# A change to a kernel

A Trainium2 kernel in raw Bass. Each change is traced through the code before it is run; then its result is given, and at the end why.

## The inputs

The reference program's inputs, by name, type and shape:

~~~text
x: float32 [32, 256, 128]
adj: float32 [32, 256, 256]
L0_gnn_W: float32 [128, 128]
L0_gnn_a: float32 [256, 1]
L1_gnn_w_se: float32 [3, 128]
L1_gnn_b_se: float32 [3]
L1_gnn_conv1_w: float32 [128, 128, 1]
L1_gnn_bn1_g: float32 [128]
L1_gnn_bn1_b: float32 [128]
L1_gnn_bn1_m: float32 [128]
L1_gnn_bn1_v: float32 [128]
L1_gnn_conv2_w: float32 [128, 128, 17]
L1_gnn_bn2_g: float32 [128]
L1_gnn_bn2_b: float32 [128]
L1_gnn_bn2_m: float32 [128]
L1_gnn_bn2_v: float32 [128]
L1_gnn_w_msg: float32 [128, 128]
L1_gnn_b_msg: float32 [128]
L1_gnn_w_ih: float32 [384, 256]
L1_gnn_b_ih: float32 [384]
L1_gnn_w_hh: float32 [384, 128]
L1_gnn_b_hh: float32 [384]
~~~

## The kernel

This version passes the check below. Parts that the changes do not touch are left out, as marked.

~~~python
import numpy as np
import concourse.bass as bass
from concourse import mybir
from contextlib import ExitStack
F32 = mybir.dt.float32
F32R = mybir.dt.float32r
BF16 = mybir.dt.bfloat16
I32 = mybir.dt.int32
ALU = mybir.AluOpType
ACT = mybir.ActivationFunctionType
AX = mybir.AxisListType
B, N, D = 32, 256, 128
PAIRS = B // 2
TAPS = 17
PAD = TAPS // 2
HALF = N // 2 + PAD
GATES = 3
S3 = 3
EPS = 1e-5
NEG = -9000000000000000.0
ALPHA = 0.2
RSQRT_SEED = 1597463007.0
FIRST_STEP, LAST_STEP = -2, PAIRS
LOOP_FROM, LOOP_TO = 2, PAIRS - 2
def kernel_body(nc, x, adj, W, a, w_se, b_se, conv1_w, bn1_g, bn1_b, bn1_m, bn1_v, conv2_w,
# ... lines 26 to 29 left out
    ROWS = [(w_se, 3), (bn1_g, 1), (bn1_b, 1), (bn1_m, 1), (bn1_v, 1), (bn2_g, 1), (bn2_b, 1),
            (bn2_m, 1), (bn2_v, 1), (b_ih, 3), (b_hh, 3)]
    C_SE, C_BN1, C_BN2, C_IH, C_HH = 0, 3, 7, 11, 14
    with ExitStack() as ctx:
        def sb(name, shape, dt=F32):
            return ctx.enter_context(nc.sbuf_tensor(name, shape, dt))
        def sem(name):
            return ctx.enter_context(nc.semaphore(name))
# ... lines 38 to 44 left out
        WT = sb("WT", [128, 128])
# ... lines 46 to 66 left out
        bnt = sb("bnt", [128, 2])
        bnscale = sb("bnscale", [128, 2])
        bnbias = sb("bnbias", [128, 2])
        gate_b = sb("gate_b", [128, 4])
# ... lines 71 to 127 left out
        diffL = sb("diffL", [128, 2, 2, HALF], F32R)
        xcu = sb("xcu", [128, 2 * N])
        ms = sb("ms", [128, 4, 132])
        msg = sb("msg", [128, 4, D])
# ... lines 132 to 140 left out
        affm = sb("affm", [128, 2, 2, N])
        nmpH = sb("nmpH", [128, 2 * N], F32R)
        nmpL = sb("nmpL", [128, 2 * N], F32R)
        xcp = sb("xcp", [128, 2 * N])
        hTb = sb("hTb", [128, 2 * N])
        xcH = sb("xcH", [128, 2 * N], F32R)
        xcL = sb("xcL", [128, 2 * N], F32R)
        tr = sb("tr", [128, 2 * N])
        tz = sb("tz", [128, 2 * N])
# ... lines 150 to 157 left out
        S = [ctx.enter_context(nc.psum_tensor(f"short{i}", [128, 512], F32)) for i in range(3)]
        P_conv2 = ctx.enter_context(nc.psum_tensor("P_conv2", [128, 512], F32))
        P_gate = [ctx.enter_context(nc.psum_tensor(f"P_gate{i}", [128, 512], F32)) for i in range(4)]
        P_r, P_z, P_ni, P_nh = P_gate
        P_hT = S[0]
        P_adjT = [S[1], S[2]]
        P_maskT = P_conv2[:, :].bitcast(BF16)
        P_c1 = P_nh
        P_ms = [P_ni, S[0]]
# ... lines 167 to 169 left out
        P_dist = [S[0], S[1]]
        P_odd = P_ni
        P_outT = S[2]
        P_nmp = S[0]
        rows_zero = sem("rows_zero")
        att_loaded = sem("att_loaded")
# ... lines 176 to 222 left out
        diffL_ready = sem("diffL_ready")
        odd_full = sem("odd_full")
        xcu_ready = sem("xcu_ready")
        ms_full = sem("ms_full")
        ms_ready = sem("ms_ready")
# ... lines 228 to 236 left out
        nmp_full = sem("nmp_full")
        nmpH_ready = sem("nmpH_ready")
        nmpL_ready = sem("nmpL_ready")
        conv2_full = sem("conv2_full")
        hTb_ready = sem("hTb_ready")
        xcp_ready = sem("xcp_ready")
        xcH_ready = sem("xcH_ready")
        xcL_ready = sem("xcL_ready")
        nh_full = sem("nh_full")
        nh_ready = sem("nh_ready")
# ... lines 247 to 265 left out
            def __init__(self, semaphore, per):
                self.sem, self.per = semaphore, per
            def start(self, pair):
                self.base, self.count = pair * self.per, 0
            def mark(self, ins):
                ins.then_inc(self.sem, 1)
                self.count += 1
                return self.base + self.count
            def end(self):
                assert self.count == self.per, (self.count, self.per)
        def steps(eng, body, prepare=None, loop_from=LOOP_FROM, loop_to=LOOP_TO):
            for s in range(FIRST_STEP, loop_from):
                body(s, s % 2, s // 2, s)
                if prepare and s == FIRST_STEP:
                    prepare()
            with eng.Fori(loop_from // 2, loop_to // 2) as i:
                for u in range(2):
                    body(2 * i + u, u, i, None)
            for s in range(loop_to, LAST_STEP + 1):
                body(s, s % 2, s // 2, s)
        def stages(at):
            if at is None:
                return True, True, True, True
            return (0 <= at + 2 < PAIRS, 0 <= at + 1 < PAIRS, 0 <= at < PAIRS, 0 <= at - 1 < PAIRS)
        def conv2_tap(k):
            return conv2_raw[:, :].rearrange("o (i k) -> o k i", k=TAPS)[:, k, :]
        CONV2_W = [conv2_tap(k) for k in range(TAPS)] + [conv2_sum[:, a, :] for a in range(TAPS // 2)]
        GROUPS = [(CONV2_W[k0:k0 + 4], w2H, w2L, k0) for k0 in range(0, len(CONV2_W), 4)]
# ... lines 294 to 296 left out
        PREP_BANKS = P_gate
        LAST_GROUPS = range(len(GROUPS) - len(PREP_BANKS), len(GROUPS))
        FIRST_GROUPS = range(0, LAST_GROUPS[0])
        SUM_GROUP = TAPS // 4
        PREP_STEP = -1
# ... lines 302 to 324 left out
            def step(s, u, half, at):
                if stages(at)[3]:
                    sp.wait_ge(x2_ready, s)
                    sp.dma_start(out_v[s - 1], x2[:, (u + 1) % 2]).then_inc(out_stored[(u + 1) % 2], 16)
                if at is None or 2 <= at + 3 < PAIRS:
                    sp.wait_ge(x1_ready, s + 2)
                    sp.dma_start(adj_sb[:, (u + 3) % 2], adj_v[s + 3]).then_inc(adj_loaded[(u + 3) % 2], 16)
                    sp.dma_start(x_sb[:, (u + 3) % 2], x_v[s + 3]).then_inc(x_loaded[(u + 3) % 2], 16)
# ... lines 333 to 336 left out
        def _(pool):
# ... lines 338 to 353 left out
            def step(s, u, half, at):
                front, mid, back, final = stages(at)
                p, q = s + 2, s + 1
                if final:
                    pool.wait_ge(ng_ready, s)
                    pool.tensor_tensor(hmn[:, :], hT[:, (u + 1) % 2, :], ng[:, :], ALU.subtract).then_inc(hmn_ready, 1)
                if back:
                    pool.wait_ge(c1_ready, s + 1)
                    pool.tensor_tensor(diff[:, :, 0, :], c1[:, :, 0, :], c1[:, :, 1, :], ALU.subtract)
                    pool.tensor_tensor(diff[:, :, 1, 0:HALF - 1], c1[:, :, 0, 1:HALF], c1[:, :, 1, 0:HALF - 1],
                                       ALU.subtract).then_inc(diff_ready, 1)
                    pool.wait_ge(feat_split, s + 1)
                    parts = feat[:, :, 0:12].rearrange("p t (a k) -> p t a k", a=2)[:, :, :, 0:S3]
# ... lines 367 to 369 left out
                    last.then_inc(feat_right, 1)
                if front:
                    chain0.start(p)
                    pool.wait_ge(seed0_ready, p + 1)
                    yy = seed0
                    for it in range(3):
# ... lines 376 to 383 left out
                        yy = rstd0
                    v = chain0.mark(pool.tensor_tensor(nr0[:, :], zeros[:, :], rstd0[:, :], ALU.subtract))
                    pool.wait_ge(chain0.sem, v)
                    pool.tensor_tensor(nmr0[:, :], nr0[:, :], mv0[:, :, 0], ALU.mult).then_inc(rstd0_ready, 1)
# ... lines 388 to 391 left out
                    pool.tensor_tensor(sprod[:, :, :], h0[:, :, :], wa[:, :, :], ALU.mult).then_inc(sprod_ready, 1)
                if front:
                    chainn.start(p)
                    pool.wait_ge(pexp_ready, p + 1)
                    v = chainn.mark(pool.tensor_tensor(pdiff[:, :], pexp[:, 0, :], pexp[:, 1, :], ALU.subtract))
                    chainn.end()
                    if mid:
# ... lines 399 to 407 left out
        def _(pe):
# ... lines 409 to 415 left out
            def prepare():
                pe.wait_ge(mid_loaded, 16 * (len(ROWS) + 4))
                pe.transpose(P_conv2[:, 0:128], conv1_raw[:, :], ident[:, :])
                pe.transpose(P_conv2[:, 128:256], msg_raw[:, :], ident[:, :])
                pe.transpose(P_conv2[:, 256:288], rows[:, :], ident[0:32, 0:32]).then_inc(prep_full, 1)
                prepare_back(FIRST_GROUPS)
            def prepare_back(groups):
                pe.wait_ge(back_loaded, 16 * 3)
                for g in groups:
                    if g == SUM_GROUP:
                        pe.wait_ge(sum_ready, 1)
                    if g >= len(PREP_BANKS):
                        pe.wait_ge(prep_dve, DVE0 + g - len(PREP_BANKS) + 1)
                    bank = PREP_BANKS[g % len(PREP_BANKS)]
                    for k, src in enumerate(GROUPS[g][0]):
                        last = pe.transpose(bank[:, 128 * k:128 * (k + 1)], src, ident[:, :])
                    last.then_inc(prep_full, 1)
            P_even = P_conv2[:, 0:N].rearrange("p (b n) -> p b n", b=2)
            P_next = P_conv2[:, N:2 * N].rearrange("p (b n) -> p b n", b=2)
            P_common = P_odd[:, 0:N].rearrange("p (b n) -> p b n", b=2)
            odd_src = (oddH[:, :, :], oddL[:, :, :])
            diff_src = [(diffH[:, :, c, :], diffL[:, :, c, :]) for c in range(2)]
            PARTS = [(TAPS + a if a < TAPS // 2 else TAPS - 1, odd_src, a, P_common) for a in range(TAPS // 2 + 1)]
            COMMON = len(PARTS)
            PARTS += [(2 * a, diff_src[0], a, P_even) for a in range(TAPS // 2 + 1)]
            PARTS += [(2 * a + 1, diff_src[1], a, P_next) for a in range(TAPS // 2)]
            def conv2(n0, n1):
                for n in range(n0, n1):
                    k, (high, low), a, result = PARTS[n]
                    first = n == 0 or PARTS[n - 1][3] is not result
                    end = n + 1 == len(PARTS) or PARTS[n + 1][3] is not result
                    for w, m in ((w2H, high), (w2H, low), (w2L, high)):
                        last = pe.matmul(result, w[:, k, :], m[:, :, a:a + N // 2], start=first and w is w2H and m is high,
                                         stop=end and w is w2L)
                    if n + 1 == COMMON:
                        last.then_inc(odd_full, 1)
                return last
            def passes(bank, wH, wL, mH, mL, start, stop):
                pe.matmul(bank, wH, mH, start=start, stop=False)
                pe.matmul(bank, wL, mH, start=False, stop=False)
                return pe.matmul(bank, wH, mL, start=False, stop=stop)
            def hidden(g, u):
                passes(P_gate[g][:, :], hhH[:, g, :], hhL[:, g, :], hTH[:, u, :], hTL[:, u, :], True, False)
            def gate(bank, g, source, mH, mL, start=False, stop=False):
                return passes(bank[:, :], ihH[:, 2 * g + source, :], ihL[:, 2 * g + source, :], mH, mL, start, stop)
            def step(s, u, half, at):
                front, mid, back, final = stages(at)
                q, uq = s + 1, (u + 1) % 2
                if back:
                    pe.wait_ge(h1_ready, s + 1)
                    if final:
                        pe.wait_ge(nmpL_ready, s)
                    for j in range(4):
                        last = pe.transpose(P_hT[:, 128 * j:128 * (j + 1)], h1[:, j, :], ident[:, :])
                    last.then_inc(hT_full, 1)
                if mid:
# ... lines 472 to 486 left out
                    if final:
                        pe.wait_ge(xcp_ready, s)
                    elif at == PREP_STEP:
                        pe.wait_ge(prep_dve, 2)
# ... lines 491 to 496 left out
                    last.then_inc(maskT_full, 1)
                if back:
                    if at == PREP_STEP + 1:
                        pe.wait_ge(prep_dve, DVE0 + len(GROUPS))
# ... lines 501 to 506 left out
                    pe.matmul(P_c1[:, :], w1H[:, :], hTL[:, u, :], start=False, stop=True).then_inc(c1_full, 1)
                    for i in range(2):
                        if i == 1:
                            pe.wait_ge(hT_whole, s + 1)
                        for j in range(2):
                            tok = slice(128 * (2 * i + j), 128 * (2 * i + j + 1))
                            last = passes(P_ms[i][:, 132 * j:132 * (j + 1)], hTH[:, u, tok], hTL[:, u, tok],
                                          w_msH[:, :], w_msL[:, :], True, True)
                        last.then_inc(ms_full, 1)
                    hidden(0, u)
                if mid:
                    pe.wait_ge(maskT_ready, q + 1)
                    pe.wait_ge(h0_ready, q + 1)
                    if at == PREP_STEP:
                        pe.wait_ge(prep_dve, DVE0 + len(FIRST_GROUPS))
                    for b in range(2):
                        n = 0
                        for hj in range(2):
                            for part in (h0H, h0L):
                                last = pe.matmul(P_zT[:, 256 * b:256 * (b + 1)], part[:, 2 * b + hj, :],
                                                 maskT[:, b, hj, :], start=(n == 0), stop=(n == 3))
                                n += 1
                    last.then_inc(zT_full, 1)
                if back:
                    pe.wait_ge(c1_ready, s + 1)
                    passes(P_nh[:, :], hhH[:, 2, :], hhL[:, 2, :], hTH[:, u, :], hTL[:, u, :],
                           True, True).then_inc(nh_full, 1)
                    pe.wait_ge(oddL_ready, s + 1)
                    pe.wait_ge(ms_ready, 2 * s + 1)
                    conv2(0, 2)
                    pe.wait_ge(feat_ready, s + 1)
                    for j in range(4):
                        last = pe.transpose(P_feat[:, 128 * j:128 * (j + 1)], feat[:, j, :], ident[:, :])
                    last.then_inc(feat_full, 1)
                    conv2(2, 3)
                if mid:
                    pe.wait_ge(zT_ready, q + 1)
                    pe.wait_ge(adjT_ready, 2 * q + 2)
                    for j in range(4):
                        last = pe.matmul(P_y[:, 128 * j:128 * (j + 1)], zT[:, j, :], W_sb[:, :],
                                         start=True, stop=True)
                    last.then_inc(y_full, 1)
                if at == PREP_STEP:
                    prepare_back(LAST_GROUPS)
                if back:
                    pe.wait_ge(lr_ready, s + 1)
                    r_v = rT[:, :, :].rearrange("k (b h) n -> k b (h n)", b=2)
                    for b in range(2):
                        for hm in range(2):
                            last = pe.matmul(P_dist[b][:, 256 * hm:256 * (hm + 1)], lT[:, 2 * b + hm, :],
                                             r_v[:, b, :], start=True, stop=True)
                        last.then_inc(dist_full, 1)
                    conv2(3, 6)
                if final:
                    pe.wait_ge(og_ready, s)
                    if mid:
                        pe.wait_ge(y_ready, q + 1)
                    o_v = og[:, :].rearrange("p (b c h) -> p b h c", b=2, h=2)
                    for b in range(2):
                        for h in range(2):
                            j = 2 * b + h
                            last = pe.transpose(P_outT[:, 128 * j:128 * (j + 1)], o_v[:, b, h, :], ident[:, :])
                    last.then_inc(outT_full, 1)
                if back:
                    conv2(6, COMMON)
                    pe.wait_ge(diffL_ready, s + 1)
                    conv2(COMMON, 18)
                    pe.wait_ge(msg_ready, s + 1)
                    pe.wait_ge(affm_ready, 2 * s + 2)
                    for b in range(2):
                        for hm in range(2):
                            last = pe.matmul(P_nmp[:, 256 * b:256 * (b + 1)], msg[:, 2 * b + hm, :],
                                             affm[:, b, hm, :], start=(hm == 0), stop=(hm == 1))
                    last.then_inc(nmp_full, 1)
                    conv2(18, len(PARTS)).then_inc(conv2_full, 1)
                    if mid:
                        pe.wait_ge(zT_ready, q + 1)
                    hidden(1, u)
                    pe.wait_ge(nmpL_ready, s + 1)
                    gate(P_r, 0, 1, nmpH[:, :], nmpL[:, :])
                    gate(P_z, 1, 1, nmpH[:, :], nmpL[:, :])
                    pe.wait_ge(xcu_ready, s + 1)
                    gate(P_ni, 2, 1, nmpH[:, :], nmpL[:, :], start=True)
                    pe.wait_ge(xcL_ready, s + 1)
                    gate(P_r, 0, 0, xcH[:, :], xcL[:, :], stop=True).then_inc(r_full, 1)
                    gate(P_z, 1, 0, xcH[:, :], xcL[:, :], stop=True).then_inc(z_full, 1)
                    gate(P_ni, 2, 0, xcH[:, :], xcL[:, :], stop=True).then_inc(ni_full, 1)
            steps(pe, step, prepare)
        @block.scalar
        def _(act):
            def copy(dst, src, scale=1.0):
                return act.activation(dst, src, ACT.Copy, scale=scale)
            act.wait_ge(prep_full, 1)
            copy(WT[:, :], S[0][:, 0:128]).then_inc(prep_act, 1)
# ... lines 601 to 604 left out
            def prepare():
                act.wait_ge(prep_full, 3)
                copy(w1H[:, :], P_conv2[:, 0:128])
                copy(w_msH[:, 0:D + S3], P_conv2[:, 128:256 + S3]).then_inc(prep_act, 1)
                prepare_back(FIRST_GROUPS)
            def prepare_back(groups):
                for g in groups:
                    sources, high, _, k0 = GROUPS[g]
                    bank = PREP_BANKS[g % len(PREP_BANKS)]
                    act.wait_ge(prep_full, FULL0 + g + 1)
                    if high is hhH:
                        copy(hhH[:, 0:2, :], bank[:, 0:256])
                        last = copy(hhH[:, 2, :], bank[:, 256:384], scale=0.5)
                    else:
                        last = copy(high[:, k0:k0 + len(sources), :], bank[:, 0:128 * len(sources)])
                    last.then_inc(prep_act, 1)
            def step(s, u, half, at):
                front, mid, back, final = stages(at)
                q, uq = s + 1, (u + 1) % 2
                if back:
                    act.wait_ge(hT_full, s + 1)
                    copy(hTH[:, u, :].rearrange("p (b c h) -> p b h c", b=2, h=2),
# ... lines 627 to 630 left out
                if mid:
                    act.wait_ge(maskT_full, q + 1)
                    copy(maskT[:, :, :, :], P_maskT).then_inc(maskT_ready, 1)
                if back:
                    act.wait_ge(c1_full, s + 1)
                    act.activation(c1[:, :, :, PAD // 2:PAD // 2 + N // 2].rearrange("p b h i -> p b i h"),
                                   P_c1[:, :].rearrange("p (b i h) -> p b i h", b=2, h=2), ACT.Relu,
                                   bias=bnbias[:, 0:1], scale=bnscale[:, 0:1]).then_inc(c1_ready, 1)
                    act.wait_ge(c1_ready, s + 1)
                    copy(oddH[:, :, :], c1[:, :, 1, :]).then_inc(oddH_ready, 1)
                if mid:
                    for b in range(2):
                        act.wait_ge(adjT_full, 2 * q + 1 + b)
                        copy(adjT[:, uq, b, :, :].rearrange("m hm (c hn) -> m hm hn c", hn=2),
                             P_adjT[b][:, :].rearrange("m (hm hn c) -> m hm hn c", hm=2, hn=2)).then_inc(adjT_ready, 1)
                if back:
                    act.wait_ge(diff_ready, s + 1)
                    copy(diffH[:, :, :, :], diff[:, :, :, :]).then_inc(diffH_ready, 1)
                if mid:
                    act.wait_ge(zT_full, q + 1)
                    copy(zT[:, :, :], P_zT[:, :]).then_inc(zT_ready, 1)
                if back:
                    act.wait_ge(feat_full, s + 1)
                    copy(lT[:, :, :], P_feat[0:32, :])
                    copy(rT[:, :, :], P_feat[32:64, :]).then_inc(lr_ready, 1)
                if back:
                    act.wait_ge(ms_ready, 2 * s + 2)
                    act.activation(msg[:, :, :], ms[:, :, 0:D], ACT.Relu).then_inc(msg_ready, 1)
                    for b in range(2):
                        act.wait_ge(dist_full, 2 * s + 1 + b)
                        act.activation(aff[:, b, :, :], P_dist[b][:, :], ACT.Exp).then_inc(aff_ready, 1)
                if mid:
                    act.wait_ge(y_ready, q + 1)
                    act.activation(yexp[:, :], y[:, :], ACT.Exp).then_inc(yexp_ready, 1)
                if at == PREP_STEP:
                    prepare_back(LAST_GROUPS)
                if back:
                    act.wait_ge(hT_whole, s + 1)
                    act.activation(hTb[:, :], hT[:, u, :], ACT.Identity, bias=bnbias[:, 1:2]).then_inc(hTb_ready, 1)
                if front:
                    act.wait_ge(mask_made, s + 3)
                    for j in range(4):
                        last = act.activation(junk_b[:, j, :], mask[:, u, j, :], ACT.Copy, accum_out=deg[:, j:j + 1])
                    last.then_inc(deg_ready, 1)
                    act.wait_ge(rstd0_ready, s + 3)
                    for j in range(4):
                        last = act.activation(h0[:, j, :], x_sb[:, u, j, :], ACT.Relu, bias=nmr0[:, j:j + 1],
                                              scale=rstd0[:, j:j + 1])
                    last.then_inc(h0_whole, 1)
                    act.wait_ge(h0_whole, s + 3)
                    copy(h0H[:, :, :], h0[:, :, :]).then_inc(h0H_ready, 1)
                if back:
                    act.wait_ge(nmp_full, s + 1)
                    copy(nmpH[:, :], P_nmp[:, :]).then_inc(nmpH_ready, 1)
                    act.wait_ge(nh_full, s + 1)
                    act.activation(nh[:, :], P_nh[:, :], ACT.Identity, bias=gate_b[:, 2:3]).then_inc(nh_ready, 1)
                if front:
                    act.wait_ge(sdiff_ready, s + 3)
                    act.activation(pexp[:, :, :], sdiff[:, :, :], ACT.Exp).then_inc(pexp_ready, 1)
                if back:
                    act.wait_ge(xcp_ready, s + 1)
                    act.activation(xcH[:, :], xcp[:, :], ACT.Relu).then_inc(xcH_ready, 1)
                    act.wait_ge(r_full, s + 1)
                    act.activation(tr[:, :], P_r[:, :], ACT.Tanh, bias=gate_b[:, 0:1], scale=0.5).then_inc(tr_ready, 1)
                    act.wait_ge(z_full, s + 1)
                    act.activation(tz[:, :], P_z[:, :], ACT.Tanh, bias=gate_b[:, 1:2], scale=0.5).then_inc(tz_ready, 1)
            steps(act, step, prepare)
        @block.vector
        def _(dve):
            n = [0]
            def link(ins):
                n[0] += 1
                ins.then_inc(prep_chain, 1)
                dve.wait_ge(prep_chain, n[0])
            dve.memset(w_msH[:, 131:132].bitcast(F32), 0.0)
            dve.memset(w_msL[:, 131:132].bitcast(F32), 0.0)
            dve.memset(b_ms[:, 131:132], 0.0)
            dve.wait_ge(prep_full, 1)
            dve.wait_ge(prep_act, 1)
            link(dve.tensor_copy(a_cols[:, :], S[0][:, 128:130]))
            link(dve.tensor_tensor(asum[:, :], a_cols[:, 0:1], a_cols[:, 1:2], ALU.add))
            dve.tensor_copy(a_bc[:, :], asum[:, 0:1].to_broadcast([128, 128])).then_inc(prep_dve, 1)
            def prepare():
                dve.wait_ge(prep_full, 3)
                dve.wait_ge(back_loaded, 16 * 3)
                taps = conv2_raw[:, :].rearrange("o (i k) -> o k i", k=TAPS)[:, 0:TAPS - 1, :]
                taps = taps.rearrange("o (a h) i -> o h a i", h=2)
                dve.tensor_tensor(conv2_sum[:, :, :], taps[:, 0], taps[:, 1], ALU.add).then_inc(sum_ready, 1)
                dve.wait_ge(prep_act, 2)
                dve.tensor_tensor(w1L[:, :], P_conv2[:, 0:128], w1H[:, :].bitcast(F32), ALU.subtract)
                dve.tensor_tensor(w_msL[:, 0:D + S3], P_conv2[:, 128:256 + S3], w_msH[:, 0:D + S3].bitcast(F32),
                                  ALU.subtract)
                dve.tensor_copy(cols[:, :], P_conv2[:, 256:288]).then_inc(prep_dve, 1)
                dve.wait_ge(prep_dve, 2)
                prepare_back(FIRST_GROUPS)
# ... lines 726 to 728 left out
                for _ in range(3):
                    link(dve.scalar_tensor_tensor(bnt[:, :], bnr[:, :], -0.5, bnr[:, :], ALU.mult, ALU.mult))
                    link(dve.tensor_tensor(bnt[:, :], bnt[:, :], bnv[:, :], ALU.mult))
                    link(dve.scalar_tensor_tensor(bnr[:, :], bnt[:, :], 1.5, bnr[:, :], ALU.add, ALU.mult))
                link(dve.tensor_tensor(bnscale[:, :], bn[:, 0, :], bnr[:, :], ALU.mult))
                link(dve.tensor_tensor(bnt[:, :], bn[:, 2, :], bnscale[:, :], ALU.mult))
                link(dve.tensor_tensor(bnbias[:, :], bn[:, 1, :], bnt[:, :], ALU.subtract))
                link(dve.tensor_tensor(gate_b[:, 0:2], cols[:, C_IH:C_IH + 2], cols[:, C_HH:C_HH + 2], ALU.add))
                link(dve.tensor_scalar(gate_b[:, 0:2], gate_b[:, 0:2], 0.5, None, ALU.mult))
# ... lines 738 to 740 left out
            def prepare_back(groups):
                for g in groups:
                    sources, high, low, k0 = GROUPS[g]
                    bank = PREP_BANKS[g % len(PREP_BANKS)][:, :].rearrange("p (k o) -> p k o", o=128)
                    dve.wait_ge(prep_act, ACT0 + g + 1)
                    if high is hhH:
                        dve.tensor_tensor(hhL[:, 0:2, :], bank[:, 0:2, :], hhH[:, 0:2, :].bitcast(F32), ALU.subtract)
                        last = dve.scalar_tensor_tensor(hhL[:, 2, :], bank[:, 2, :], 0.5, hhH[:, 2, :].bitcast(F32),
                                                        ALU.mult, ALU.subtract)
                    else:
                        k1 = k0 + len(sources)
                        last = dve.tensor_tensor(low[:, k0:k1, :], bank[:, 0:len(sources), :],
                                                 high[:, k0:k1, :].bitcast(F32), ALU.subtract)
                    last.then_inc(prep_dve, 1)
            cf, cm = Chain(front_chain, 12), Chain(mid_chain, 16)
            cb, ce = Chain(back_chain, 4), Chain(final_chain, 1)
            def step(s, u, half, at):
                front, mid, back, final = stages(at)
                p, up = s + 2, u
                q, uq = s + 1, (u + 1) % 2
                e, ue = s - 1, (u + 1) % 2
                if final:
                    dve.wait_ge(ni_full, e + 1)
                    dve.wait_ge(rn_ready, e + 1)
                    dve.tensor_tensor(npre[:, :], rn[:, :], P_ni[:, :], ALU.add).then_inc(npre_ready, 1)
                if back:
                    cb.start(s)
                    dve.wait_ge(hT_ready, s + 1)
                    dve.tensor_tensor(hTL[:, u, :].rearrange("p (b c h) -> p b h c", b=2, h=2),
                                      P_hT[:, :].rearrange("p (b h c) -> p b h c", b=2, h=2),
                                      hTH[:, u, :].bitcast(F32).rearrange("p (b c h) -> p b h c", b=2, h=2),
                                      ALU.subtract).then_inc(hTL_ready, 1)
                    dve.tensor_copy(hT[:, u, :].rearrange("p (b c h) -> p b h c", b=2, h=2),
                                    P_hT[:, :].rearrange("p (b h c) -> p b h c", b=2, h=2)).then_inc(hT_whole, 1)
                if front:
                    cf.start(p)
                    dve.wait_ge(x_loaded[up], 16 * (half + 1) + 16)
# ... lines 778 to 792 left out
                    dve.tensor_scalar(seed0[:, :].bitcast(I32), var0[:, :].bitcast(I32), -0.5, RSQRT_SEED,
                                      ALU.mult, ALU.add).then_inc(seed0_ready, 1)
                if back:
                    dve.wait_ge(oddH_ready, s + 1)
                    dve.tensor_tensor(oddL[:, :, :], c1[:, :, 1, :], oddH[:, :, :].bitcast(F32), ALU.subtract).then_inc(oddL_ready, 1)
                    dve.wait_ge(ms_full, 2 * s + 1)
                    dve.tensor_tensor(ms[:, 0:2, :], P_ms[0][:, 0:264].rearrange("p (j c) -> p j c", j=2),
                                      b_ms[:, :].unsqueeze(1).to_broadcast([128, 2, 132]), ALU.add).then_inc(ms_ready, 1)
                    dve.wait_ge(ms_full, 2 * s + 2)
                    dve.tensor_tensor(ms[:, 2:4, :], P_ms[1][:, 0:264].rearrange("p (j c) -> p j c", j=2),
                                      b_ms[:, :].unsqueeze(1).to_broadcast([128, 2, 132]), ALU.add).then_inc(ms_ready, 1)
                    dve.wait_ge(ms_ready, 2 * s + 2)
                    s_bc = ms[:, :, D:D + S3].unsqueeze(2).to_broadcast([128, 4, 2, S3])
                    vm = cb.mark(dve.tensor_copy(
                        feat[:, :, 0:6].rearrange("p t (a k) -> p t a k", a=2).bitcast(F32R), s_bc))
# ... lines 808 to 810 left out
                    dve.tensor_tensor(feat[:, :, 6:12].rearrange("p t (a k) -> p t a k", a=2), s_bc,
                                      feat[:, :, 0:6].rearrange("p t (a k) -> p t a k", a=2),
                                      ALU.subtract).then_inc(feat_split, 1)
                    dve.wait_ge(cb.sem, vq)
                    vq = cb.mark(dve.reduce_sum(nsq[:, :], sq[:, :, :], AX.X))
                    dve.wait_ge(cb.sem, vq)
                    both = feat[:, :, 12:80].rearrange("p t (a k) -> p t a k", a=2)
                    nsq_bc = nsq[:, :].unsqueeze(2).to_broadcast([128, 4, 2])
                    vm = cb.mark(dve.tensor_copy(both[:, :, :, 0].bitcast(F32R), nsq_bc))
                    dve.wait_ge(feat_right, s + 1)
                    dve.wait_ge(cb.sem, vm)
                    dve.tensor_tensor(both[:, :, :, 1], nsq_bc, both[:, :, :, 0], ALU.subtract).then_inc(feat_ready, 1)
                    dve.wait_ge(diffH_ready, s + 1)
                    dve.tensor_tensor(diffL[:, :, :, :], diff[:, :, :, :], diffH[:, :, :, :].bitcast(F32),
                                      ALU.subtract).then_inc(diffL_ready, 1)
                if final:
                    ce.start(e)
                    dve.wait_ge(hmn_ready, e + 1)
                    dve.wait_ge(tz_ready, e + 1)
                    v = ce.mark(dve.scalar_tensor_tensor(zw[:, :], tz[:, :], 1.0, hmn[:, :], ALU.add, ALU.mult))
                    dve.wait_ge(ce.sem, v)
                    dve.scalar_tensor_tensor(og[:, :], zw[:, :], 0.5, ng[:, :], ALU.mult, ALU.add).then_inc(og_ready, 1)
                    ce.end()
                if mid:
                    cm.start(q)
                    dve.wait_ge(y_full, q + 1)
                    dve.tensor_tensor(y[:, :].rearrange("p (j f) -> p j f", j=4),
                                      P_y[:, :].rearrange("p (j f) -> p j f", j=4),
                                      rden[:, uq, :].unsqueeze(2).to_broadcast([128, 4, D]), ALU.mult).then_inc(y_ready, 1)
                if back:
                    for b in range(2):
                        dve.wait_ge(aff_ready, 2 * s + 1 + b)
                        dve.tensor_tensor(affm[:, b, :, :], aff[:, b, :, :], adjT[:, u, b, :, :], ALU.mult).then_inc(affm_ready, 1)
                if final:
                    dve.wait_ge(outT_full, e + 1)
                    if at is None or at >= 3:
                        dve.wait_ge(out_stored[ue], 16 * (half - 1 + u))
                    dve.tensor_tensor(x2[:, ue], P_outT[:, :].rearrange("p (j f) -> p j f", j=4), x1[:, ue],
                                      ALU.add).then_inc(x2_ready, 1)
                if mid:
                    dve.wait_ge(y_ready, q + 1)
                    v = cm.mark(dve.scalar_tensor_tensor(xsum[:, :, :], y[:, :].rearrange("p (j f) -> p j f", j=4), 0.0,
                                                         x_sb[:, uq], ALU.max, ALU.add))
                    dve.wait_ge(yexp_ready, q + 1)
                    v = cm.mark(dve.tensor_scalar(eneg[:, :, :], yexp[:, :].rearrange("p (j f) -> p j f", j=4), 1.0, -1.0,
                                                  ALU.min, ALU.add))
                    dve.wait_ge(cm.sem, v)
                    dve.tensor_tensor(x1[:, uq], xsum[:, :, :], eneg[:, :, :], ALU.add).then_inc(x1_ready, 1)
                    dve.wait_ge(x1_ready, q + 1)
                    for j in range(4):
                        v = dve.bn_stats(st1[:, j, :], x1[:, uq, j, :])
                    v = cm.mark(v)
                if front:
                    dve.wait_ge(deg_ready, p + 1)
                    dve.tensor_scalar(some[:, 0, :], deg[:, :], 0.0, None, ALU.is_gt)
                if mid:
                    dve.wait_ge(cm.sem, v)
                if front:
                    vs = cf.mark(dve.tensor_scalar(some[:, 1, :], deg[:, :], float(N), None, ALU.is_ge))
                if mid:
                    for j in range(4):
                        v = dve.bn_aggr(mv1[:, j, :], st1[:, j, :])
                    v = cm.mark(v)
                if front:
                    dve.wait_ge(cf.sem, vs)
                    vfill = cf.mark(dve.tensor_scalar(fill[:, :, :], some[:, :, :], -1.0, -NEG, ALU.add, ALU.mult))
                if mid:
                    dve.wait_ge(cm.sem, v)
                    v = cm.mark(dve.tensor_scalar(var1[:, :], mv1[:, :, 1], EPS, None, ALU.add))
                    vg = cm.mark(dve.tensor_tensor(g1[:, :, :], x1[:, uq], mv1[:, :, 0].unsqueeze(2).to_broadcast([128, 4, D]),
                                                   ALU.subtract))
                    dve.wait_ge(cm.sem, v)
                    v = cm.mark(dve.tensor_scalar(seed1[:, :].bitcast(I32), var1[:, :].bitcast(I32), -0.5, RSQRT_SEED,
                                                  ALU.mult, ALU.add))
                    for it in range(3):
                        old, new = (seed1, yb1, seed1)[it], (yb1, seed1, rstd1)[it]
                        dve.wait_ge(cm.sem, v)
                        v = cm.mark(dve.scalar_tensor_tensor(ya1[:, :], old[:, :], -0.5, old[:, :], ALU.mult, ALU.mult))
                        dve.wait_ge(cm.sem, v)
                        v = cm.mark(dve.tensor_tensor(ya1[:, :], ya1[:, :], var1[:, :], ALU.mult))
                        dve.wait_ge(cm.sem, v)
                        v = cm.mark(dve.scalar_tensor_tensor(new[:, :], ya1[:, :], 1.5, old[:, :], ALU.add, ALU.mult))
                    dve.wait_ge(cm.sem, v)
                    dve.scalar_tensor_tensor(h1[:, :, :], g1[:, :, :], 0.0,
                                             rstd1[:, :].unsqueeze(2).to_broadcast([128, 4, D]),
                                             ALU.max, ALU.mult).then_inc(h1_ready, 1)
                    cm.end()
                if at == PREP_STEP:
                    prepare_back(LAST_GROUPS)
                if front:
                    dve.wait_ge(sprod_ready, p + 1)
                    v = cf.mark(dve.reduce_sum(srow[:, :], sprod[:, :, :], AX.X))
                    dve.wait_ge(h0H_ready, p + 1)
                    dve.tensor_tensor(h0L[:, :, :], h0[:, :, :], h0H[:, :, :].bitcast(F32), ALU.subtract).then_inc(h0_ready, 1)
                    dve.wait_ge(cf.sem, v)
                    v = cf.mark(dve.scalar_tensor_tensor(erow[:, :], srow[:, :], ALPHA, srow[:, :], ALU.mult, ALU.max))
                    dve.wait_ge(cf.sem, v)
                    v = cf.mark(dve.tensor_tensor(cand[:, :, :], some[:, :, :],
                                                  erow[:, :].unsqueeze(1).to_broadcast([128, 2, 4]), ALU.mult))
                    dve.wait_ge(cf.sem, v)
                    v = cf.mark(dve.tensor_tensor(cand[:, :, :], cand[:, :, :], fill[:, :, :], ALU.add))
                    dve.wait_ge(cf.sem, v)
                    v = cf.mark(dve.tensor_tensor(rmax[:, :], cand[:, 0, :], cand[:, 1, :], ALU.max))
                    dve.wait_ge(cf.sem, v)
                    dve.tensor_tensor(sraw[:, 0, :], erow[:, :], rmax[:, :], ALU.subtract)
                    v = cf.mark(dve.tensor_scalar(sraw[:, 1, :], rmax[:, :], -1.0, NEG, ALU.mult, ALU.add))
                    dve.wait_ge(cf.sem, v)
                    dve.tensor_scalar(sdiff[:, :, :], sraw[:, :, :], 0.0, None, ALU.min).then_inc(sdiff_ready, 1)
                if back:
                    dve.wait_ge(hTb_ready, s + 1)
                    dve.wait_ge(odd_full, s + 1)
                    dve.scalar_tensor_tensor(xcu[:, :].rearrange("p (n h) -> p n h", h=2),
                                             P_odd[:, 0:N].unsqueeze(2).to_broadcast([128, N, 2]), bnscale[:, 1:2],
                                             hTb[:, :].rearrange("p (n h) -> p n h", h=2),
                                             ALU.mult, ALU.add).then_inc(xcu_ready, 1)
                    dve.wait_ge(nmpH_ready, s + 1)
                    dve.tensor_tensor(nmpL[:, :], P_nmp[:, :], nmpH[:, :].bitcast(F32), ALU.subtract).then_inc(nmpL_ready, 1)
                    dve.wait_ge(xcu_ready, s + 1)
                    dve.wait_ge(conv2_full, s + 1)
                    dve.scalar_tensor_tensor(xcp[:, :].rearrange("p (n h) -> p n h", h=2),
                                             P_conv2[:, :].rearrange("p (h n) -> p n h", h=2), bnscale[:, 1:2],
                                             xcu[:, :].rearrange("p (n h) -> p n h", h=2),
                                             ALU.mult, ALU.add).then_inc(xcp_ready, 1)
                if front:
                    dve.wait_ge(dsum_ready, p + 1)
                    vd = cf.mark(dve.scalar_tensor_tensor(den[:, :], pexp[:, 1, :], float(N), dsum[:, :], ALU.mult, ALU.add))
                    dve.wait_ge(cf.sem, vd)
                    dve.reciprocal(rden[:, up, :], den[:, :])
                    cf.end()
                if back:
                    dve.wait_ge(xcH_ready, s + 1)
                    dve.scalar_tensor_tensor(xcL[:, :], xcp[:, :], 0.0, xcH[:, :].bitcast(F32),
                                             ALU.max, ALU.subtract).then_inc(xcL_ready, 1)
                    dve.wait_ge(nh_ready, s + 1)
                    dve.wait_ge(tr_ready, s + 1)
                    dve.scalar_tensor_tensor(rn[:, :], tr[:, :], 1.0, nh[:, :], ALU.add, ALU.mult).then_inc(rn_ready, 1)
                    cb.end()
            steps(dve, step, prepare, loop_from=LOOP_FROM + 2)
NAMES = ["x", "adj", "L0_gnn_W", "L0_gnn_a", "L1_gnn_w_se", "L1_gnn_b_se", "L1_gnn_conv1_w", "L1_gnn_bn1_g",
         "L1_gnn_bn1_b", "L1_gnn_bn1_m", "L1_gnn_bn1_v", "L1_gnn_conv2_w", "L1_gnn_bn2_g", "L1_gnn_bn2_b",
         "L1_gnn_bn2_m", "L1_gnn_bn2_v", "L1_gnn_w_msg", "L1_gnn_b_msg", "L1_gnn_w_ih", "L1_gnn_b_ih",
         "L1_gnn_w_hh", "L1_gnn_b_hh"]
def kernel(**inputs):
    import concourse.bacc as bacc
    from concourse.bass_utils import run_bass_kernel_spmd
    nc = bacc.Bacc("TRN2", target_bir_lowering=False, num_devices=1)
    arrays, args = {}, []
    for name in NAMES:
        v = np.ascontiguousarray(inputs[name])
        arrays[f"in_{name}"] = v
        args.append(nc.dram_tensor(f"in_{name}", v.shape, mybir.dt.from_np(v.dtype), kind="ExternalInput").ap())
    args.append(nc.dram_tensor("out_x", (B, N, D), F32, kind="ExternalOutput").ap())
    kernel_body(nc, *args)
    result = run_bass_kernel_spmd(nc, [arrays], core_ids=[0])
    return result.results[0]["out_x"]
~~~

## The check

Each version is built for the chip and then run in the instruction-level simulator with its race detector on. The run must end, and the outputs must be finite and agree with the reference within bounds. A version can fail by a data race, a semaphore race, a deadlock, NaN or inf, wrong values, a read of memory that it has not written, or a refusal by the build. The simulator fills memory that was never written with NaN and refuses most reads of bytes that still belong to an earlier tile.

## Change 1, to the kernel above

~~~diff
--- before.py
+++ after.py
@@ -533,12 +533,12 @@
                            True, True).then_inc(nh_full, 1)
                     pe.wait_ge(oddL_ready, s + 1)
                     pe.wait_ge(ms_ready, 2 * s + 1)
-                    conv2(0, 2)
+                    conv2(0, 3)
                     pe.wait_ge(feat_ready, s + 1)
                     for j in range(4):
                         last = pe.transpose(P_feat[:, 128 * j:128 * (j + 1)], feat[:, j, :], ident[:, :])
                     last.then_inc(feat_full, 1)
-                    conv2(2, 3)
+                    conv2(3, 5)
                 if mid:
                     pe.wait_ge(zT_ready, q + 1)
                     pe.wait_ge(adjT_ready, 2 * q + 2)
@@ -556,7 +556,7 @@
                             last = pe.matmul(P_dist[b][:, 256 * hm:256 * (hm + 1)], lT[:, 2 * b + hm, :],
                                              r_v[:, b, :], start=True, stop=True)
                         last.then_inc(dist_full, 1)
-                    conv2(3, 6)
+                    conv2(5, 7)
                 if final:
                     pe.wait_ge(og_ready, s)
                     if mid:
@@ -568,7 +568,7 @@
                             last = pe.transpose(P_outT[:, 128 * j:128 * (j + 1)], o_v[:, b, h, :], ident[:, :])
                     last.then_inc(outT_full, 1)
                 if back:
-                    conv2(6, COMMON)
+                    conv2(7, COMMON)
                     pe.wait_ge(diffL_ready, s + 1)
                     conv2(COMMON, 18)
                     pe.wait_ge(msg_ready, s + 1)
@@ -684,12 +684,13 @@
                     copy(nmpH[:, :], P_nmp[:, :]).then_inc(nmpH_ready, 1)
                     act.wait_ge(nh_full, s + 1)
                     act.activation(nh[:, :], P_nh[:, :], ACT.Identity, bias=gate_b[:, 2:3]).then_inc(nh_ready, 1)
+                if back:
+                    act.wait_ge(xcp_ready, s + 1)
+                    act.activation(xcH[:, :], xcp[:, :], ACT.Relu).then_inc(xcH_ready, 1)
                 if front:
                     act.wait_ge(sdiff_ready, s + 3)
                     act.activation(pexp[:, :, :], sdiff[:, :, :], ACT.Exp).then_inc(pexp_ready, 1)
                 if back:
-                    act.wait_ge(xcp_ready, s + 1)
-                    act.activation(xcH[:, :], xcp[:, :], ACT.Relu).then_inc(xcH_ready, 1)
                     act.wait_ge(r_full, s + 1)
                     act.activation(tr[:, :], P_r[:, :], ACT.Tanh, bias=gate_b[:, 0:1], scale=0.5).then_inc(tr_ready, 1)
                     act.wait_ge(z_full, s + 1)
@@ -847,6 +848,13 @@
                         dve.wait_ge(out_stored[ue], 16 * (half - 1 + u))
                     dve.tensor_tensor(x2[:, ue], P_outT[:, :].rearrange("p (j f) -> p j f", j=4), x1[:, ue],
                                       ALU.add).then_inc(x2_ready, 1)
+                if back:
+                    dve.wait_ge(hTb_ready, s + 1)
+                    dve.wait_ge(odd_full, s + 1)
+                    dve.scalar_tensor_tensor(xcu[:, :].rearrange("p (n h) -> p n h", h=2),
+                                             P_odd[:, 0:N].unsqueeze(2).to_broadcast([128, N, 2]), bnscale[:, 1:2],
+                                             hTb[:, :].rearrange("p (n h) -> p n h", h=2),
+                                             ALU.mult, ALU.add).then_inc(xcu_ready, 1)
                 if mid:
                     dve.wait_ge(y_ready, q + 1)
                     v = cm.mark(dve.scalar_tensor_tensor(xsum[:, :, :], y[:, :].rearrange("p (j f) -> p j f", j=4), 0.0,
@@ -897,9 +905,23 @@
                     cm.end()
                 if at == PREP_STEP:
                     prepare_back(LAST_GROUPS)
+                if back:
+                    dve.wait_ge(nmpH_ready, s + 1)
+                    dve.tensor_tensor(nmpL[:, :], P_nmp[:, :], nmpH[:, :].bitcast(F32), ALU.subtract).then_inc(nmpL_ready, 1)
+                    dve.wait_ge(xcu_ready, s + 1)
+                    dve.wait_ge(conv2_full, s + 1)
+                    dve.scalar_tensor_tensor(xcp[:, :].rearrange("p (n h) -> p n h", h=2),
+                                             P_conv2[:, :].rearrange("p (h n) -> p n h", h=2), bnscale[:, 1:2],
+                                             xcu[:, :].rearrange("p (n h) -> p n h", h=2),
+                                             ALU.mult, ALU.add).then_inc(xcp_ready, 1)
                 if front:
                     dve.wait_ge(sprod_ready, p + 1)
                     v = cf.mark(dve.reduce_sum(srow[:, :], sprod[:, :, :], AX.X))
+                if back:
+                    dve.wait_ge(xcH_ready, s + 1)
+                    dve.scalar_tensor_tensor(xcL[:, :], xcp[:, :], 0.0, xcH[:, :].bitcast(F32),
+                                             ALU.max, ALU.subtract).then_inc(xcL_ready, 1)
+                if front:
                     dve.wait_ge(h0H_ready, p + 1)
                     dve.tensor_tensor(h0L[:, :, :], h0[:, :, :], h0H[:, :, :].bitcast(F32), ALU.subtract).then_inc(h0_ready, 1)
                     dve.wait_ge(cf.sem, v)
@@ -916,21 +938,6 @@
                     v = cf.mark(dve.tensor_scalar(sraw[:, 1, :], rmax[:, :], -1.0, NEG, ALU.mult, ALU.add))
                     dve.wait_ge(cf.sem, v)
                     dve.tensor_scalar(sdiff[:, :, :], sraw[:, :, :], 0.0, None, ALU.min).then_inc(sdiff_ready, 1)
-                if back:
-                    dve.wait_ge(hTb_ready, s + 1)
-                    dve.wait_ge(odd_full, s + 1)
-                    dve.scalar_tensor_tensor(xcu[:, :].rearrange("p (n h) -> p n h", h=2),
-                                             P_odd[:, 0:N].unsqueeze(2).to_broadcast([128, N, 2]), bnscale[:, 1:2],
-                                             hTb[:, :].rearrange("p (n h) -> p n h", h=2),
-                                             ALU.mult, ALU.add).then_inc(xcu_ready, 1)
-                    dve.wait_ge(nmpH_ready, s + 1)
-                    dve.tensor_tensor(nmpL[:, :], P_nmp[:, :], nmpH[:, :].bitcast(F32), ALU.subtract).then_inc(nmpL_ready, 1)
-                    dve.wait_ge(xcu_ready, s + 1)
-                    dve.wait_ge(conv2_full, s + 1)
-                    dve.scalar_tensor_tensor(xcp[:, :].rearrange("p (n h) -> p n h", h=2),
-                                             P_conv2[:, :].rearrange("p (h n) -> p n h", h=2), bnscale[:, 1:2],
-                                             xcu[:, :].rearrange("p (n h) -> p n h", h=2),
-                                             ALU.mult, ALU.add).then_inc(xcp_ready, 1)
                 if front:
                     dve.wait_ge(dsum_ready, p + 1)
                     vd = cf.mark(dve.scalar_tensor_tensor(den[:, :], pexp[:, 1, :], float(N), dsum[:, :], ALU.mult, ALU.add))
@@ -938,9 +945,6 @@
                     dve.reciprocal(rden[:, up, :], den[:, :])
                     cf.end()
                 if back:
-                    dve.wait_ge(xcH_ready, s + 1)
-                    dve.scalar_tensor_tensor(xcL[:, :], xcp[:, :], 0.0, xcH[:, :].bitcast(F32),
-                                             ALU.max, ALU.subtract).then_inc(xcL_ready, 1)
                     dve.wait_ge(nh_ready, s + 1)
                     dve.wait_ge(tr_ready, s + 1)
                     dve.scalar_tensor_tensor(rn[:, :], tr[:, :], 1.0, nh[:, :], ALU.add, ALU.mult).then_inc(rn_ready, 1)
~~~

### Trace

1. Hunks in order.
 - PE: `conv2(0, 2)`, `(2, 3)`, `(3, 6)`, `(6, COMMON)` become `(0, 3)`, `(3, 5)`, `(5, 7)`, `(7, COMMON)`; bank P_odd = P_ni, buffers oddH, oddL.
 - ACT: the `xcp_ready` wait and xcH Relu move ahead of the pexp Exp.
 - DVE: xcu moves up to just after x2 (hTb_ready, odd_full, xcu_ready).
 - DVE: nmpL and xcp move ahead of the sprod reduction (banks S[0], P_conv2).
 - DVE: xcL moves between that reduction and the `h0H_ready` wait.
 - DVE: the old copies of these blocks are removed.

2. The PE split. PARTS has 9 common entries, then 9 even and 8 odd ones, 26 in all. The ranges 0–3, 3–5, 5–7, 7–9, 9–18, 18–26 cover each once, in the old order. `first` depends on n alone, so one start falls at n=0 and `odd_full` rises once, at n=8. Do the added early parts need later data? All nine use odd_src, guarded by `pe.wait_ge(oddL_ready, s + 1)`. Interleaved matmuls stand at the same gaps, so no new start flag falls inside the open P_ni group. Closed.

3. xcu in its new place. Trip s=0: DVE waits hTb_ready 1 and odd_full 1. ACT reaches hTb after aff, which needs dist_full, and after yexp, which needs y_ready; DVE issued y before. PE reaches n=8 after lr_ready, og_ready (final only) and y_ready, all fed by earlier DVE work. Does PE or ACT need x1 or h1 from behind xcu? ACT's front block comes after hTb; PE's h1 wait is `s + 1`, produced at step s-1. No cycle forms. At s=15 mid and front are false and the same chain holds; at s=16 back is false.

4. xcu's memory. P_ni is next written by `gate(P_ni, 2, 1, ...)` behind `pe.wait_ge(xcu_ready, s + 1)`; between lie only P_conv2, S[0], P_z and P_r writes. The bank stays clear of PE during the read. hTb's next overwrite waits `hT_whole`, which DVE raises in the next step after xcu. xcu itself is read only by xcp, behind `xcu_ready`. Closed by those waits.

5. nmpL and xcp before the front work. nmpH_ready s+1 needs ACT through deg, h0, h0H and nmp_full. Can ACT stall on DVE front work now behind nmpL? ACT's front waits ahead of nmpH are mask_made, rstd0_ready and h0_whole. seed0 is issued early in the DVE step, and Pool turns it into rstd0. The mask_made producer is in lines left out, but none of the moved blocks contains one. nmp_full needs msg, affm and diffL, all earlier. conv2_full follows on PE without another DVE wait. No cycle.

6. The ACT/DVE crossing. ACT now runs nmpH, nh, xcp wait, xcH, sdiff wait, pexp, tr. DVE runs nmpL, xcp, sprod sum, xcH wait, xcL, h0H, ..., sdiff, dsum, rn. Would the old ACT order have hung here? Yes: xcL would await xcH behind pexp behind sdiff. The ACT hunk puts xcH first, so xcp precedes xcH precedes xcL precedes sdiff precedes pexp. sprod comes from Pool after h0; Pool awaits pexp only later. PE's r_full needs xcL, not sdiff. Middle trip s=6, p=8: xcp_ready 7, xcH_ready 7, xcL_ready 7, then sdiff_ready 9 and pexp_ready 9. Closed.

7. Overwrites. xcH, xcL, nmpL of step s against PE's step s-1 gates: DVE began with `dve.wait_ge(ni_full, e + 1)`, and xcH follows xcp_ready. For tr and tz, the prior rn and zw precede xcp on DVE. xcp's previous reader on ACT ended before `xcL`, which waited xcH_ready; xcL's own read is covered by the `ni_full` wait, since PE waited for xcL_ready before it raised ni_full. Bank S[0] is reused by hT behind `nmpL_ready, s`; P_conv2 by maskT behind `xcp_ready, s`.

8. Weakened implication: xcL_ready no longer implies h0L or sdiff finished. PE's reader waits `h0_ready, q + 1` itself; ACT's waits sdiff_ready; den waits dsum_ready. h0L's overwrite follows this step's y_full, after the prior zT reads.

9. Chain counts. No moved instruction calls mark, so cf 12, cm 16 and cb 4 stay. Is `v` lost across xcL? The block assigns nothing, so `wait_ge(cf.sem, v)` still names the reduction. Operands and engines are unchanged, hence nothing new for the build; xcL's read of xcp is covered by xcH_ready.

10. Weighing: no fault found. The riskiest access is xcL's wait on xcH ahead of sdiff, closed by ACT's `act.wait_ge(xcp_ready, s + 1)` now before `sdiff_ready`. Left-out PE lines 472–486 and Pool lines might lean on the old order; nothing printed shows it. The forecast is a pass.

Verdict before the run: it passes the check (chance of passing: 87 in 100).

### Result

The version passed the check.

## Why change 1 passed

A near version deadlocked:

~~~text
DeadlockException: Deadlock detected!
simulate(): machine quiescent with 47 timeline(s) still parked — deadlock:
  core 0 I-1905: parked on SemWait { wait: SyncWait { sync_type: semaphore, id: 128, ant_name: Some("sdiff_ready"), wait_mode: sem_ge_imm, wait_value: Some(3), wait_reg: None }, receive_overhead_ns: 8 }
  core 0 I-2499: parked on SemWait { wait: SyncWait { sync_type: semaphore, id: 172, ant_name: Some("xcH_ready"), wait_mode: sem_ge_imm, wait_value: Some(1), wait_reg: None }, receive_overhead_ns: 7 }
[cut]
~~~

From that version to this one:

~~~diff
--- before.py
+++ after.py
@@ -685,10 +685,11 @@
                     act.wait_ge(nh_full, s + 1)
                     act.activation(nh[:, :], P_nh[:, :], ACT.Identity, bias=gate_b[:, 2:3]).then_inc(nh_ready, 1)
+                if back:
+                    act.wait_ge(xcp_ready, s + 1)
+                    act.activation(xcH[:, :], xcp[:, :], ACT.Relu).then_inc(xcH_ready, 1)
                 if front:
                     act.wait_ge(sdiff_ready, s + 3)
                     act.activation(pexp[:, :, :], sdiff[:, :, :], ACT.Exp).then_inc(pexp_ready, 1)
                 if back:
-                    act.wait_ge(xcp_ready, s + 1)
-                    act.activation(xcH[:, :], xcp[:, :], ACT.Relu).then_inc(xcH_ready, 1)
                     act.wait_ge(r_full, s + 1)
                     act.activation(tr[:, :], P_r[:, :], ACT.Tanh, bias=gate_b[:, 0:1], scale=0.5).then_inc(tr_ready, 1)
~~~

The place where this change could most easily have broken is the crossing between ACT and DVE. DVE now issues xcL, behind `dve.wait_ge(xcH_ready, s + 1)`, before the block that ends in `sdiff_ready`. ACT issues pexp behind `act.wait_ge(sdiff_ready, s + 3)`. Each engine passes its waits in program order, so ACT must issue the xcH Relu before it waits for sdiff. The passing version does that: `act.wait_ge(xcp_ready, s + 1)` and the Relu stand ahead of the `if front:` block. xcp itself is issued on DVE before the `xcH_ready` wait, so the order is xcp, xcH, xcL, sdiff, pexp, with no cycle.

The near version kept the Relu behind pexp. Its message shows I-1905 parked on sdiff_ready for 3 and I-2499 on xcH_ready for 1. Both values are those of s = 0, where s + 3 = 3 and s + 1 = 1, the first step in which back and front are both true. ACT waits for the sdiff that DVE has not reached, and DVE waits for the xcH that ACT has not reached. The two versions differ only in the place of that Relu and its wait.

The rule that decides is in the code's waits, and the message confirms it.

On a chip. No chip run of this version is shown, and a pass in the simulator leaves that open.

The trace in hindsight. Step 6 decided it: it names the cycle the old ACT order would have made, "xcL would await xcH behind pexp behind sdiff", and the near version's run shows exactly that pair. The recount of PARTS holds: 9 + 9 + 8 = 26, and at s = 6 the values 7 and 9 are right. Step 7 is right that "Bank S[0] is reused by hT behind `nmpL_ready, s`". Step 3 is inexact where it lists y_ready among PE's waits on trip s = 0: that wait stands under `if final:`, like og_ready, so PE does not meet it there, and the conclusion is unaffected. Steps 3 and 5 rested partly on left-out lines, the mask_made producer and the PE lines before maskT; the pass settles that doubt for the simulator.

To carry over. When a DVE block that waits for an ACT result is moved ahead of a DVE block that ACT waits for, check that ACT issues that result before its own wait, at the first step where both blocks run.
